# A change to a kernel

A Trainium2 kernel in Tile. Each change is traced through the code before it is run; then its result is given, and at the end why.

## The inputs

From the reference program:

~~~python
kernel_name = 'mk_cond_seq_d1_seqx_r2_b22e02'
~~~

The reference program's inputs, by name, type and shape:

~~~text
x: float32 [2, 2048, 576]
cond_1152: float32 [2, 576]
L0_cond_W_qkv: float32 [576, 1728]
L0_cond_b_qkv: float32 [1728]
L0_cond_W_proj: float32 [576, 576]
L0_cond_b_proj: float32 [576]
L0_cond_W_fc1: float32 [576, 2304]
L0_cond_b_fc1: float32 [2304]
L0_cond_W_fc2: float32 [2304, 576]
L0_cond_b_fc2: float32 [576]
L0_cond_W_ada: float32 [576, 3456]
L0_cond_b_ada: float32 [3456]
~~~

## The kernel

This version passes the check below. Parts that the changes do not touch are left out, as marked.

~~~python
import math
from contextlib import ExitStack
import concourse.bass as bass
import concourse.tile as tile
from concourse import mybir
from concourse.bass import ds, ts
from concourse.masks import make_identity
from concourse._compat import with_exitstack
F32 = mybir.dt.float32
AF = mybir.ActivationFunctionType
ALU = mybir.AluOpType
AX = mybir.AxisListType
PSUM = bass.MemoryType.PSUM
DRAM = bass.MemoryType.DRAM
P = 128
EPS = 1e-06
@with_exitstack
def dit_block_kernel(
    ctx: ExitStack,
    tc: tile.TileContext,
    x: bass.AP,
    cond: bass.AP,
# ... lines 23 to 33 left out
):
    nc = tc.nc
    B, L, C = x.shape
    H = 16
    D = C // H
    FF = w_fc1.shape[1]
    SCALE = D ** (-0.5)
    KC = (C + P - 1) // P
    KL = C - (KC - 1) * P
    CP = KC * P
    QB = 512
    NQB = L // QB
    TB = QB // P
    HA = D + 1
    NF = FF // P
    C2 = C // 2
    HALF = L // 2
    NG = HALF // (2 * P)
    def seq(ins):
        return tc.keep_in_program_order(ins)
    def rows(kc):
        return P if kc < KC - 1 else KL + 1
    def pieces(w):
        return w[0 : (KC - 1) * P].rearrange("(kc p) n -> p kc n", p=P), w[(KC - 1) * P : C]
    const = ctx.enter_context(tc.tile_pool(name="const", bufs=1))
    scratch = ctx.enter_context(tc.tile_pool(name="scratch", bufs=1, space=DRAM))
    qk_d = [scratch.tile([2 * C, L], F32, name=f"qk_d{b}") for b in range(B)]
    v_d = [scratch.tile([L, H * HA], F32, name=f"v_d{b}") for b in range(B)]
    wpr_d = [scratch.tile([C + 1, C], F32, name=f"wpr_d{b}") for b in range(B)]
    w2_d = [scratch.tile([FF, C], F32, name=f"w2_d{b}") for b in range(B)]
    gb_d = [scratch.tile([C], F32, name=f"gb_d{b}") for b in range(B)]
    NB = B * NQB
    o_d = [scratch.tile([C, QB], F32, name=f"o_d{k}") for k in range(NB)]
    sum_d = [scratch.tile([H, QB], F32, name=f"sum_d{k}") for k in range(NB)]
    rec_d = [scratch.tile([H, QB], F32, name=f"rec_d{k}") for k in range(NB)]
    m_d = [scratch.tile([P, TB], F32, name=f"m_d{u}") for u in range(NB * H)]
    ident = const.tile([P, P], F32, name="ident")
    make_identity(nc, ident)
    qscale = const.tile([P, 1], F32, name="qscale")
    nc.vector.memset(qscale, 1.0)
    nc.vector.memset(qscale[0:64, :], SCALE)
    mod = const.tile([P, 4, KC, B], F32, name="mod")
    nc.vector.memset(mod, 0.0)
    nc.vector.memset(mod[KL : KL + 1, :, KC - 1, :], 1.0)
    def stats_of(pool, src, mv, name):
        st = pool.tile([P, 2, nc.vector.BN_STATS_DIM], F32, tag="st", name=f"st_{name}", bufs=4)
        for n in range(2):
            seq(nc.vector.bn_stats(out=st[:, n, :], in_=src[:, ts(n, C2)]))
        seq(nc.vector.bn_aggr(out=mv, in_=st))
    def rstd_of(pool, mvs, name):
        n = mvs.shape[1]
        rs = pool.tile([P, TB], F32, tag="rs", name=f"rs_{name}", bufs=2)
        y = rs[:, :n]
        v = pool.tile([P, TB], F32, tag="va", name=f"va_{name}", bufs=2)[:, :n]
        t = pool.tile([P, TB], F32, tag="te", name=f"te_{name}", bufs=2)[:, :n]
        whole = lambda a: a.bitcast(mybir.dt.int32)
        seq(nc.vector.tensor_scalar_add(v, mvs[:, :, 1], EPS))
        seq(nc.vector.tensor_single_scalar(whole(t), whole(v), 1, op=ALU.arith_shift_right))
# ... lines 92 to 96 left out
        for _ in range(3):
# ... lines 98 to 100 left out
        nm = pool.tile([P, TB], F32, tag="nm", name=f"nm_{name}", bufs=2)
# ... lines 102 to 106 left out
        return rs, nm
    def modulated(dst, pt, norm, kc, b, on_act):
        sc, sh = (mod[:, 2 * norm + i, kc, b : b + 1] for i in range(2))
        if on_act:
            seq(nc.scalar.activation(dst, pt, AF.Identity, bias=sh, scale=sc))
        else:
            seq(nc.vector.tensor_scalar(dst, pt, sc, sh, op0=ALU.mult, op1=ALU.add))
    with ExitStack() as front:
        enter = front.enter_context
        ps_w = enter(tc.tile_pool(name="ps_w", bufs=3, space=PSUM))
        ps_b = enter(tc.tile_pool(name="ps_b", bufs=2, space=PSUM))
        def wide(name):
            return ps_w.tile([P, 2, 512], F32, tag="w", name=name)
        def bank(name):
            return ps_b.tile([P, 512], F32, tag="b", name=name)
        evp = enter(tc.tile_pool(name="ev", bufs=4))
        wq_p = enter(tc.tile_pool(name="wqkv", bufs=1))
        hp = enter(tc.tile_pool(name="h", bufs=2))
        lnp = enter(tc.tile_pool(name="ln", bufs=4))
        ap = enter(tc.tile_pool(name="ada", bufs=1))
        awp = enter(tc.tile_pool(name="ada_w", bufs=2))
        wgp = enter(tc.tile_pool(name="wg", bufs=3))
        c_in = ap.tile([B, CP], F32, name="c_in")
        nc.vector.memset(c_in, 0.0)
        nc.vector.memset(c_in[:, C : C + 1], 1.0)
        c_raw = ap.tile([B, C], F32, name="c_raw")
        seq(nc.sync.dma_start(out=c_raw, in_=cond))
        def load_ada(part):
            cols = ts(part, C)
            wa = awp.tile([P, KC, C], F32, tag="wa", name=f"wa_{part}")
            main, last = pieces(w_ada)
            seq(nc.sync.dma_start(out=wa[:, 0 : KC - 1, :], in_=main[:, :, cols]))
            seq(nc.sync.dma_start(out=wa[0:KL, KC - 1, :], in_=last[:, cols]))
            seq(nc.sync.dma_start(out=wa[KL : KL + 1, KC - 1, :], in_=b_ada[cols].unsqueeze(0)))
            return wa
        def queries_keys_values(b, tb):
            mvs = lnp.tile([P, TB, nc.vector.BN_AGGR_DIM], F32, tag="mv", name=f"mv_{b}_{tb}", bufs=2)
            xts, xns = [], []
            for i in range(TB):
                xt = lnp.tile([P, C], F32, tag="xt", name=f"xt_{b}_{tb}_{i}", bufs=8)
# ... lines 147 to 152 left out
            for i in range(TB):
                xn = lnp.tile([P, CP], F32, tag="xn", name=f"xn_{b}_{tb}_{i}", bufs=6)
# ... lines 155 to 163 left out
            hT = hp.tile([P, KC, QB], F32, tag="hT", name=f"hT_{b}_{tb}")
# ... lines 165 to 170 left out
            for m in range(2 * C // P):
# ... lines 172 to 182 left out
                ev = evp.tile([P, QB], F32, tag="ev", name=f"ev_{b}_{tb}_{m}")
# ... lines 184 to 191 left out
            for i in range(TB):
# ... lines 193 to 205 left out
                vt = evp.tile([P, H, HA], F32, tag="vt", name=f"vt_{b}_{t}", bufs=3)
# ... lines 207 to 219 left out
        w_in = wq_p.tile([P, KC, 3 * C], F32, name="w_in")
        main, last = pieces(w_qkv)
# ... lines 222 to 230 left out
        pt = bank("pt_c")
        for kc in range(KC):
            seq(nc.tensor.transpose(pt[:, ts(kc, B)], c_in[:, ts(kc, P)], ident[:B, :B]))
        cT = ap.tile([P, KC, B], F32, name="cT")
        seq(nc.vector.tensor_copy(cT.rearrange("p k b -> p (k b)"), pt[:, 0 : KC * B]))
        c_bc = ap.tile([P, B, KC, P], F32, name="c_bc")
# ... lines 237 to 268 left out
        def gates(part, made):
            wa = was.pop(part)
            for b in range(B):
# ... lines 272 to 283 left out
                g = ap.tile([P, C], F32, name=f"gate_{part}_{b}")
# ... lines 285 to 291 left out
        def gated(jobs):
            ws = []
            def load(i):
                src, rows_, n = jobs[i][:3]
                w = wgp.tile([P, 3, C], F32, tag="wg_in", name=f"wgi_{i}")
                seq(nc.gpsimd.dma_start(out=w[:rows_, :n, :], in_=src))
                ws.append(w)
# ... lines 299 to 302 left out
            for i, (_, rows_, n, gs, dsts) in enumerate(jobs):
                if i + 2 < len(jobs):
                    load(i + 2)
                for b in range(B):
                    wg = wgp.tile([P, 3, C], F32, tag="wg", name=f"wg_{i}_{b}")
# ... lines 308 to 316 left out
        def later():
# ... lines 318 to 329 left out
            half = [ap.tile([P, C], F32, name=f"half_{b}") for b in range(B)]
            for b in range(B):
                seq(nc.vector.tensor_scalar_mul(half[b], g2[b], 0.5))
                r = ap.tile([1, C], F32, name=f"b2_{b}")
# ... lines 334 to 375 left out
        for _ in rest:
            pass
    NU = NB * H
    with ExitStack() as main_part:
        pool = lambda name, bufs, **kw: main_part.enter_context(
            tc.tile_pool(name=name, bufs=bufs, **kw)
# ... lines 382 to 387 left out
        np_ = pool("n", 2)
        bp = pool("blk", 2)
        mp = pool("mlp", 2)
        xp = pool("xn", 4)
        class Unit:
            def __init__(self, u):
                self.u = u
                self.blk, self.h = divmod(u, H)
                self.b, self.qb = divmod(self.blk, NQB)
                self.es = {}
            def load_keys(self):
                u, b, h = self.u, self.b, self.h
                self.kT = kp.tile([P, HALF], F32, tag="kT", name=f"kT_{u}")
                self.qT = kp.tile([P, QB], F32, tag="qT", name=f"qT_{u}")
                for i in range(2):
                    at = ds(64 * i, D)
                    seq(
                        nc.sync.dma_start(
                            out=self.kT[at, :], in_=qk_d[b][ds(C + h * D, D), ts(i, HALF)]
                        )
                    )
                    seq(
                        nc.sync.dma_start(
                            out=self.qT[at, :], in_=qk_d[b][ds(h * D, D), ts(self.qb, QB)]
                        )
                    )
            def load_values(self):
                self.v = kp.tile([P, L // P * HA + 64 - HA], F32, tag="v", name=f"v_{self.u}")
                nt = L // P * HA
                seq(nc.vector.memset(self.v[:, nt:], 0.0))
                seq(
                    nc.sync.dma_start(
                        out=self.v[:, :nt].rearrange("p (t e) -> p t e", e=HA),
                        in_=v_d[self.b].rearrange("(t p) e -> p t e", p=P)[
                            :, :, ds(self.h * HA, HA)
                        ],
                    )
                )
            def scores(self, g):
                e = ep.tile([P, 2, 2, QB], F32, tag="e", name=f"e_{self.u}_{g}")
                self.es[g] = e
                tiles = []
                for j in range(2):
                    s = ps_s.tile([P, 2, 512], F32, tag="s", name=f"s_{self.u}_{g}_{j}")
                    for i in range(2):
                        at = ds(64 * i, D)
                        for c in range(2):
                            seq(
                                nc.tensor.matmul(
                                    s[ts(c, 64), i, :],
                                    lhsT=self.kT[at, ds((2 * g + j) * P + 64 * c, 64)],
                                    rhs=self.qT[at, :],
                                    start=True,
                                    stop=True,
                                )
                            )
                    tiles.append(s)
                return tiles
            def keep(self, g, tiles):
                for j, s in enumerate(tiles):
                    seq(nc.scalar.copy(self.es[g][:, j], s))
            def maxima(self, g):
                e = self.es[g].rearrange("p j i n -> p (j i n)")
                top = lambda out, x, y: seq(nc.vector.tensor_max(out, x, y))
                if g == 0:
                    return
                if g == 1:
                    self.acc = np_.tile([P, 4 * QB], F32, tag="acc", name=f"acc_{self.u}", bufs=1)
                    top(self.acc, self.es[0].rearrange("p j i n -> p (j i n)"), e)
                    return
                a = self.acc
                if g < NG - 1:
                    top(a, a, e)
                    return
                h = 2 * QB
                top(a[:, :h], a[:, :h], a[:, h:])
                top(a[:, :QB], a[:, :QB], a[:, QB:h])
                top(a[:, h:], e[:, :h], e[:, h:])
                top(a[:, h : h + QB], a[:, h : h + QB], a[:, h + QB :])
                self.am = a[:, :QB]
                top(self.am, a[:, :QB], a[:, h : h + QB])
            def turn(self):
                self.pt = bank(f"mt_{self.u}").rearrange("p (i n) -> p i n", i=TB)
                for i in range(TB):
                    seq(
                        nc.tensor.transpose(
                            self.pt[:, i, :],
                            self.am.rearrange("p (n i) -> p i n", i=TB)[:, i, :],
                            ident,
                        )
                    )
            def across(self):
                mx = np_.tile([P, TB], F32, tag="mx", name=f"mx_{self.u}")
                seq(nc.vector.tensor_reduce(out=mx, in_=self.pt, op=ALU.max, axis=AX.X))
                seq(nc.sync.dma_start(out=m_d[self.u], in_=mx))
                self.m = np_.tile([P, QB], F32, tag="m", name=f"m_{self.u}")
                flat = m_d[self.u].rearrange("p i -> (p i)")
                seq(nc.sync.dma_start(out=self.m, in_=flat.partition_broadcast(P)))
            def less(self, g):
                e = self.es[g].rearrange("p j i n -> p (j i) n")
                m = self.m.unsqueeze(1).to_broadcast([P, 4, QB])
                seq(nc.vector.tensor_sub(e, e, m))
            def exps(self, g):
                e = self.es[g].rearrange("p j i n -> p (j i n)")
                seq(nc.scalar.activation(e, e, AF.Exp))
            def weigh(self, g):
                if g == 0:
                    self.av = ps_v.tile([P, 2, 512], F32, tag="av", name=f"av_{self.u}")
                e = self.es.pop(g)
                for j in range(2):
                    for r in range(2):
                        for i in range(2):
                            c = 2 * g + j
                            seq(
                                nc.tensor.matmul(
                                    self.av[ts(i, 64), r, :],
                                    lhsT=self.v[ts(r, 64), ds((c + i * (HALF // P)) * HA, 64)],
                                    rhs=e[ts(r, 64), j, i, :],
                                    start=(c == 0),
                                    stop=(c == HALF // P - 1),
                                )
                            )
            def take(self):
                self.up = np_.tile([P, QB], F32, tag="up", name=f"up_{self.u}", bufs=1)
                seq(nc.scalar.copy(self.up, self.av[:, 0, :]))
                seq(nc.vector.tensor_add(self.up, self.up, self.av[:, 1, :]))
            def store(self):
                o = np_.tile([P, QB], F32, tag="o", name=f"o_{self.u}", bufs=1)
                seq(nc.scalar.copy(o[:HA, :], self.up[64 : 64 + HA, :]))
                seq(nc.vector.tensor_add(o[:HA, :], o[:HA, :], self.up[:HA, :]))
                seq(nc.sync.dma_start(out=o_d[self.blk][ts(self.h, D), :], in_=o[1:HA, :]))
                seq(nc.sync.dma_start(out=sum_d[self.blk][ds(self.h, 1), :], in_=o[0:1, :]))
        NT3 = 3
        state = {"wpr": None, "turn": 0}
        flat_rows = lambda t: t.rearrange("h (a x) -> (h a) x", x=H * QB // P)
        def bank(name):
            return ps_f.tile([P, 512], F32, tag="f", name=name)
        def room(name):
            if not state["busy"]:
                state["turn"] += 1
                if state["turn"] % 3:
                    t = ps_s.tile([P, 2, 512], F32, tag="s", name=name)
                    return [t[:, n, :] for n in range(2)]
            return [bank(f"{name}_{n}") for n in range(2)]
        def load_cols(key, w, bias, lo, n):
            t = mp.tile([P, KC, 2 * P], F32, tag="w1", name=f"w1_{key}_{lo}")
            main, last = pieces(w)
            cols = ds(lo, n)
            seq(nc.gpsimd.dma_start(out=t[:, 0 : KC - 1, :n], in_=main[:, :, cols]))
            seq(nc.gpsimd.dma_start(out=t[0:KL, KC - 1, :n], in_=last[:, cols]))
            seq(
                nc.gpsimd.dma_start(out=t[KL : KL + 1, KC - 1, :n], in_=bias[cols].unsqueeze(0))
            )
            return t
        def load_square(key, src):
            if state["wpr"] is None or state["wpr"][0] != key:
                t = bp.tile([P, KC, C], F32, tag="wpr", name=f"wpr_{key}", bufs=1)
                rest, bias = src
                main = rest[0 : (KC - 1) * P].rearrange("(kc p) n -> p kc n", p=P)
                seq(nc.gpsimd.dma_start(out=t[:, 0 : KC - 1, :], in_=main))
                seq(nc.gpsimd.dma_start(out=t[0:KL, KC - 1, :], in_=rest[(KC - 1) * P : C]))
                seq(nc.gpsimd.dma_start(out=t[KL : KL + 1, KC - 1, :], in_=bias))
                state["wpr"] = (key, t)
            return state["wpr"][1]
        def load_x(key, b, qb):
            xs = []
            for i in range(TB):
                t = bp.tile([P, C], F32, tag="x2", name=f"x2_{key}_{i}", bufs=6)
                seq(nc.gpsimd.dma_start(out=t, in_=x[b, ts(qb * TB + i, P), :]))
                xs.append(t)
            return xs
        def normed(key, xs, mvs):
            xns, by = [], []
            def make(lo, hi):
                if not by:
                    by.extend(rstd_of(bp, mvs, key))
                rs, nm = by
                for i in range(lo, hi):
                    xn = xp.tile([P, CP], F32, tag="xn", name=f"xn_{key}_{i}")
                    seq(nc.vector.memset(xn[:, C:CP], 0.0))
                    seq(
                        nc.scalar.activation(
                            xn[:, 0:C], xs[i], AF.Identity,
                            bias=nm[:, i : i + 1], scale=rs[:, i : i + 1],
                        )
                    )
                    xns.append(xn)
            half = TB // 2
            return xns, [lambda: make(0, half), lambda: make(half, TB)]
        def turned(key, xns, norm, b):
            h2 = bp.tile([P, KC, QB], F32, tag="big", name=f"h_{key}")
            state["h"] = h2
            for kc in range(0, KC, 2):
                n = min(2, KC - kc)
                pt = room(f"pt_{key}_{kc}")
                for j in range(n):
                    for i in range(TB):
                        seq(
                            nc.tensor.transpose(
                                pt[j][:, ts(i, P)], xns[i][:, ts(kc + j, P)], ident
                            )
                        )
                def take(kc=kc, n=n, pt=pt):
                    for j in range(n):
                        modulated(h2[:, kc + j, :], pt[j], norm, kc + j, b, True)
                yield 0.5 * n, take
        made = {}
        def tokens(b, tb):
            key = f"q{b}_{tb}"
            xs = load_x(key, b, tb)
            mvs = bp.tile([P, TB, nc.vector.BN_AGGR_DIM], F32, tag="mv", name=f"mv_{key}")
            yield
            yield
            for i in range(0, TB, 2):
                stats_of(bp, xs[i], mvs[:, i, :], f"{key}_{i}")
                stats_of(bp, xs[i + 1], mvs[:, i + 1, :], f"{key}_{i + 1}")
                yield
            made[key], steps = normed(key, xs, mvs)
            for f in steps:
                f()
                yield
        def projections(b, tb):
            key = f"q{b}_{tb}"
            wv = load_square("v", (w_qkv[:, 2 * C :], b_qkv[2 * C :].unsqueeze(0)))
            pairs = [(m, min(2, 2 * C // P - m)) for m in range(0, 2 * C // P, 2)]
            ws = {m: load_cols(key, w_qkv, b_qkv, m * P, n * P) for m, n in pairs[:2]}
            yield from turned(key, made.pop(key), 0, b)
            hT = state["h"]
            for at, (m, n) in enumerate(pairs):
                w = ws.pop(m)
                ev = mp.tile([P, 2, QB], F32, tag="gT", name=f"ev_{key}_{m}", bufs=5)
                for j in range(n):
                    if j == 0:
                        pq = room(f"pq_{key}_{m}") if not state["busy"] else [bank(f"pq_{key}_{m}")]
                    elif len(pq) == j:
                        pq.append(bank(f"pq_{key}_{m}_{j}"))
                    for kc in range(KC):
                        seq(
                            nc.tensor.matmul(
                                pq[j],
                                lhsT=w[: rows(kc), kc, ts(j, P)],
                                rhs=hT[: rows(kc), kc, :],
                                start=(kc == 0),
                                stop=(kc == KC - 1),
                            )
                        )
                    def take(m=m, n=n, j=j, src=pq[j], ev=ev):
                        by = SCALE if m + j < C // P else qscale if m + j == C // P else 1.0
                        seq(nc.scalar.activation(ev[:, j, :], src, AF.Copy, scale=by))
                        if j == n - 1:
                            to = qk_d[b][ds(m * P, n * P), ts(tb, QB)]
                            seq(
                                nc.gpsimd.dma_start(
                                    out=to.rearrange("(j p) q -> p j q", p=P), in_=ev[:, :n, :]
                                )
                            )
                    if j == n - 1 and at + 2 < len(pairs):
                        m2, n2 = pairs[at + 2]
                        ws[m2] = load_cols(key, w_qkv, b_qkv, m2 * P, n2 * P)
                    yield 4.27, take
            for i in range(TB):
                pv = room(f"pv_{key}_{i}")
                for n in range(2):
                    for kc in range(KC):
                        seq(
                            nc.tensor.matmul(
                                pv[n][:, :C2],
                                lhsT=hT[: rows(kc), kc, ts(i, P)],
                                rhs=wv[: rows(kc), kc, ts(n, C2)],
                                start=(kc == 0),
                                stop=(kc == KC - 1),
                            )
                        )
                def take(i=i, pv=pv):
                    t = mp.tile([P, 2 * QB], F32, tag="gT", name=f"vt_{key}_{i}", bufs=5)
                    vt = t[:, : H * HA].rearrange("p (n h e) -> p n h e", n=2, h=H // 2)
                    seq(nc.vector.memset(vt[:, :, :, 0:1], 1.0))
                    for n in range(2):
                        src = pv[n][:, :C2].rearrange("p (h d) -> p h d", d=D)
                        seq(nc.scalar.copy(vt[:, n, :, 1:HA], src))
                    seq(
                        nc.gpsimd.dma_start(
                            out=v_d[b][ts(tb * TB + i, P), :], in_=t[:, : H * HA]
                        )
                    )
                if i == TB - 1 and tb == NQB - 1:
                    squares(0)
                yield 4.95, take
        outs = {}
        later = []
        def flush():
            for f in later:
                f()
            later.clear()
        def squares(k):
            b = k // NQB
            return load_square(f"p{b}", (wpr_d[b][0:C], wpr_d[b][C : C + 1]))
        def gather(k):
            sums = bp.tile([P, H * QB // P], F32, tag="sums", name=f"sums_{k}")
            seq(nc.gpsimd.dma_start(out=sums, in_=flat_rows(sum_d[k])))
            oT = bp.tile([P, KC, QB], F32, tag="big", name=f"oT_{k}")
# ... lines 689 to 699 left out
            seq(nc.vector.reciprocal(sums, sums))
            seq(nc.gpsimd.dma_start(out=flat_rows(rec_d[k]), in_=sums))
            yield
            recs = []
            for kc in range(KC + 2):
                if kc < KC:
                    m = P if kc < KC - 1 else KL
                    r = bp.tile([P, C], F32, tag="r", name=f"r_{k}_{kc}", bufs=3)[:, :QB]
                    f = kc * P
                    while f < kc * P + m:
                        n = min(D - f % D, kc * P + m - f)
                        seq(
                            nc.sync.dma_start(
                                out=r[ds(f - kc * P, n), :],
                                in_=rec_d[k][f // D, :].partition_broadcast(n),
                            )
                        )
# ... lines 717 to 722 left out
        begun = {}
        def load_w1(k, f):
            return load_cols(f"b{k}", w_fc1, b_fc1, f * P, 2 * P)
        def begin(k):
            b, qb = divmod(k, NQB)
            oT = outs.pop(k)
            wpr = squares(k)
            x2s = load_x(f"b{k}", b, qb)
            w1s = {f: load_w1(k, f) for f in (0, 2)}
            gb = bp.tile([P, C], F32, tag="r", name=f"gb_{k}", bufs=3)
            seq(nc.gpsimd.dma_start(out=gb, in_=gb_d[b].partition_broadcast(P)))
            mvs = bp.tile([P, TB, nc.vector.BN_AGGR_DIM], F32, tag="mv", name=f"mv2_{k}")
            xns, steps = normed(f"b{k}", x2s, mvs)
            begun[k] = (x2s, w1s, xns, steps, gb)
            for i in range(TB):
                po = room(f"po_{k}_{i}")
                for n in range(2):
                    for kc in range(KC):
                        seq(
                            nc.tensor.matmul(
                                po[n][:, :C2],
                                lhsT=oT[: rows(kc), kc, ts(i, P)],
                                rhs=wpr[: rows(kc), kc, ts(n, C2)],
                                start=(kc == 0),
                                stop=(kc == KC - 1),
                            )
                        )
                def residual(i=i, po=po):
                    for n in range(2):
                        to = x2s[i][:, ts(n, C2)]
                        seq(nc.vector.tensor_add(to, po[n][:, :C2], to))
                    stats_of(bp, x2s[i], mvs[:, i, :], f"2_{k}_{i}")
                yield 4.95, residual
            if k + 1 < NB and (k + 1) // NQB != b:
                squares(k + 1)
        def block(k):
            b, qb = divmod(k, NQB)
            if k not in begun:
                yield from begin(k)
                for f in begun[k][3]:
                    yield 0.0, f
            x2s, w1s, xns, _, gb = begun.pop(k)
            extra = [
                lambda i=i: seq(nc.vector.tensor_add(x2s[i], x2s[i], gb)) for i in range(TB)
            ]
            w2m = w2_d[b].rearrange("(f p) n -> p f n", p=P)
            w2s = {}
            def load_w2(f):
                t = mp.tile([P, 2, C], F32, tag="w2", name=f"w2_{k}_{f}", bufs=NF // NT3 // 2)
                seq(nc.gpsimd.dma_start(out=t, in_=w2m[:, f : f + 2, :]))
                w2s[f] = t
            for f in range(0, NF // NT3, 2):
                load_w2(f)
            yield from turned(f"b{k}", xns, 1, b)
            h2 = state["h"]
            per = NF // NT3
            gTs = {}
            def up_to(f):
                w1 = w1s.pop(f)
                gT = mp.tile([P, 2, QB], F32, tag="gT", name=f"gT_{k}_{f}", bufs=5)
                gTs[f] = gT
                pf = [] if state["busy"] else room(f"pf_{k}_{f}")
                for j in range(2):
                    if len(pf) == j:
                        pf.append(bank(f"pf_{k}_{f}_{j}"))
                    for kc in range(KC):
                        seq(
                            nc.tensor.matmul(
                                pf[j],
                                lhsT=w1[: rows(kc), kc, ts(j, P)],
                                rhs=h2[: rows(kc), kc, :],
                                start=(kc == 0),
                                stop=(kc == KC - 1),
                            )
                        )
                    def first(j=j, src=pf[j]):
                        seq(nc.scalar.copy(gT[:, j, :], src))
                        if j == 0:
                            if extra:
                                extra.pop(0)()
                            return
                        t = mp.tile([P, 2, QB], F32, tag="th", name=f"th_{k}_{f}", bufs=1)
                        seq(nc.scalar.activation(t, gT, AF.Square, scale=0.044715**0.5))
                        seq(
                            nc.vector.scalar_tensor_tensor(
                                t, t, 1.0, gT, op0=ALU.add, op1=ALU.mult
                            )
                        )
                        def second():
                            seq(nc.scalar.activation(t, t, AF.Tanh, scale=(2.0 / math.pi) ** 0.5))
                            seq(
                                nc.vector.scalar_tensor_tensor(
                                    gT, t, 1.0, gT, op0=ALU.add, op1=ALU.mult
                                )
                            )
                        later.append(second)
                    if j == 1 and f + 4 < NF:
                        w1s[f + 4] = load_w1(k, f + 4)
                    yield 4.27, first
            def down(part):
                f0 = part * per
                for i in range(TB):
                    py = room(f"py_{k}_{part}_{i}")
                    for n in range(2):
                        for j in range(per):
                            f = f0 + j
                            seq(
                                nc.tensor.matmul(
                                    py[n][:, :C2],
                                    lhsT=gTs[f - f % 2][:, f % 2, ts(i, P)],
                                    rhs=w2s[f - f % 2][:, f % 2, ts(n, C2)],
                                    start=(j == 0),
                                    stop=(j == per - 1),
                                )
                            )
                    def add(i=i, py=py):
                        for n in range(2):
                            to = x2s[i][:, ts(n, C2)]
                            seq(nc.vector.tensor_add(to, py[n][:, :C2], to))
                        if part == NT3 - 1:
                            seq(
                                nc.gpsimd.dma_start(
                                    out=out[b, ts(qb * TB + i, P), :], in_=x2s[i]
                                )
                            )
                    if i == TB - 1:
                        for f in range(f0 + per, min(NF, f0 + 2 * per), 2):
                            load_w2(f)
                    yield 5.94, add
            for f in range(0, NF, 2):
                yield from up_to(f)
                if f and f % per == 0:
                    yield from down(f // per - 1)
            flush()
            last = down(NT3 - 1)
            yield next(last)
            yield next(last)
            steps = []
            if len(work) > 1 and work[1][2] == k + 1 and work[1][0] is None:
                yield from begin(k + 1)
                steps = list(begun[k + 1][3])
            for cost, add in last:
                def both(add=add, f=steps.pop(0) if steps else None):
                    add()
                    if f is not None:
                        f()
                yield cost, both
        units = [Unit(u) for u in range(NU)]
        AHEAD = NG + 3
        RATE = 2.66
        work = [[tokens(1, tb), projections(1, tb), None] for tb in range(NQB)]
        credit = 12.0
        state["busy"] = True
        units[0].load_keys()
        while work[0][0] is not None:
            if next(work[0][0], 0) == 0:
                work[0][0] = None
        def advance():
            for item in work[:2]:
                if item[0] is not None:
                    if next(item[0], 0) == 0:
                        item[0] = None
                    return
        def fill(floor):
            nonlocal credit
            credit = min(credit + RATE, 20.0)
            advance()
            while work and credit > floor:
                if work[0][0] is not None:
                    break
                step = next(work[0][1], None)
                if step is None:
                    work.pop(0)
                    continue
                credit -= step[0]
                return step
            return 0.0, None
        turning = None
        for G in range(-AHEAD, NU * NG + 1):
            u, g = divmod(G, NG)
            su, sg = divmod(G + AHEAD, NG)
            if sg == 1 and su + 1 < NU:
                units[su + 1].load_keys()
            if g == 1 and -1 <= u and u + 1 < NU:
                units[u + 1].load_values()
            tiles = units[su].scores(sg) if su < NU else None
            if tiles:
                units[su].keep(sg, tiles)
            cost, done = fill(-8.0 if G < 0 or g % 2 == 0 else RATE)
            lu, lg = divmod(G + 1, NG)
            if 0 <= G + 1 < NU * NG:
                units[lu].less(lg)
                units[lu].exps(lg)
            if tiles:
                units[su].maxima(sg)
                if sg == NG - 1:
                    turning = units[su]
            flush()
            if done is not None:
                done()
            if 0 <= G < NU * NG:
                units[u].weigh(g)
            if turning is not None and sg != NG - 1:
                turning.turn()
                turning.across()
                turning = None
            if 0 <= G < NU * NG and g == NG - 1:
                units[u].take()
                def store(done=units[u]):
                    done.store()
                    if done.h == H - 1:
                        k = done.blk
                        work.append([gather(k), block(k), k])
                later.append(store)
        state["busy"] = False
        while work:
            credit = 8.0
            flush()
            while work[0][0] is not None:
                advance()
            _, done = fill(0.0)
            if done is not None:
                done()
_INS = [
    "x",
# ... lines 948 to 959 left out
_OUTS = [((2, 2048, 576), "float32")]
def kernel(**inputs):
# ... lines 962 to 968 left out
    for name in _INS:
        a = _np.ascontiguousarray(inputs[name])
        arrays[f"in_{name}_dram"] = a
        args.append(
            nc.dram_tensor(
# ... lines 974 to 976 left out
    for i, (shape, dtype) in enumerate(_OUTS):
        dt = _mybir.dt.from_np(_np.dtype(dtype))
        args.append(nc.dram_tensor(f"out_{i}_dram", shape, dt, kind="ExternalOutput").ap())
# ... lines 980 to 985 left out
~~~

## The check

Each version is built for the chip and then run in the instruction-level simulator with its race detector on. The run must end, and the outputs must be finite and agree with the reference within bounds. A version can fail by a data race, a semaphore race, a deadlock, NaN or inf, wrong values, a read of memory that it has not written, or a refusal by the build. The simulator fills memory that was never written with NaN and refuses most reads of bytes that still belong to an earlier tile. Tile gives a tile its slot at its first write; tiles of one tag take their slots in the order in which the code first writes them, while other ready work may be reordered; a deadlock over slots is found when the kernel is built. The race detector takes semaphore waits and drains, with what follows from them, as order. Queue order serves between TensorE's matmuls and transposes, except in the row-tile case below; on another engine it does not order a compute instruction's write after an earlier compute instruction's read, whatever the distance. It also counts as data races, when nothing orders them, two engines on one PSUM bank and 32-partition quadrant, reads included; two matmuls from different row tiles of one tiling mode into one bank and quadrant; and two Pool instructions in which different Q7 cores both read or both write the same 16 partitions, the cores being counted from each operand's start partition. A wait on an engine's compute instruction covers its earlier compute instructions. Most reads of SBUF or PSUM bytes last written under another tensor's name are refused, padding included.

## Change 1, to the kernel above

~~~diff
--- before.py
+++ after.py
@@ -447,25 +447,18 @@
                 for j, s in enumerate(tiles):
                     seq(nc.scalar.copy(self.es[g][:, j], s))
             def maxima(self, g):
-                e = self.es[g].rearrange("p j i n -> p (j i n)")
+                one, two = (self.es[g][:, j].rearrange("p i n -> p (i n)") for j in range(2))
                 top = lambda out, x, y: seq(nc.vector.tensor_max(out, x, y))
                 if g == 0:
-                    return
-                if g == 1:
-                    self.acc = np_.tile([P, 4 * QB], F32, tag="acc", name=f"acc_{self.u}", bufs=1)
-                    top(self.acc, self.es[0].rearrange("p j i n -> p (j i n)"), e)
+                    self.acc = np_.tile([P, 2 * QB], F32, tag="acc", name=f"acc_{self.u}", bufs=1)
+                    top(self.acc, one, two)
                     return
                 a = self.acc
-                if g < NG - 1:
-                    top(a, a, e)
-                    return
-                h = 2 * QB
-                top(a[:, :h], a[:, :h], a[:, h:])
-                top(a[:, :QB], a[:, :QB], a[:, QB:h])
-                top(a[:, h:], e[:, :h], e[:, h:])
-                top(a[:, h : h + QB], a[:, h : h + QB], a[:, h + QB :])
-                self.am = a[:, :QB]
-                top(self.am, a[:, :QB], a[:, h : h + QB])
+                top(a, a, one)
+                top(a, a, two)
+                if g == NG - 1:
+                    self.am = a[:, :QB]
+                    top(self.am, a[:, :QB], a[:, QB:])
             def turn(self):
                 self.pt = bank(f"mt_{self.u}").rearrange("p (i n) -> p i n", i=TB)
                 for i in range(TB):
@@ -522,13 +515,13 @@
         flat_rows = lambda t: t.rearrange("h (a x) -> (h a) x", x=H * QB // P)
         def bank(name):
             return ps_f.tile([P, 512], F32, tag="f", name=name)
-        def room(name):
+        def room(name, n=2):
             if not state["busy"]:
                 state["turn"] += 1
                 if state["turn"] % 3:
                     t = ps_s.tile([P, 2, 512], F32, tag="s", name=name)
-                    return [t[:, n, :] for n in range(2)]
-            return [bank(f"{name}_{n}") for n in range(2)]
+                    return [t[:, i, :] for i in range(2)]
+            return [bank(f"{name}_{i}") for i in range(n)]
         def load_cols(key, w, bias, lo, n):
             t = mp.tile([P, KC, 2 * P], F32, tag="w1", name=f"w1_{key}_{lo}")
             main, last = pieces(w)
@@ -552,7 +545,7 @@
         def load_x(key, b, qb):
             xs = []
             for i in range(TB):
-                t = bp.tile([P, C], F32, tag="x2", name=f"x2_{key}_{i}", bufs=6)
+                t = bp.tile([P, C], F32, tag="x2", name=f"x2_{key}_{i}", bufs=8)
                 seq(nc.gpsimd.dma_start(out=t, in_=x[b, ts(qb * TB + i, P), :]))
                 xs.append(t)
             return xs
@@ -576,21 +569,18 @@
             return xns, [lambda: make(0, half), lambda: make(half, TB)]
         def turned(key, xns, norm, b):
             h2 = bp.tile([P, KC, QB], F32, tag="big", name=f"h_{key}")
-            state["h"] = h2
-            for kc in range(0, KC, 2):
-                n = min(2, KC - kc)
-                pt = room(f"pt_{key}_{kc}")
-                for j in range(n):
-                    for i in range(TB):
-                        seq(
-                            nc.tensor.transpose(
-                                pt[j][:, ts(i, P)], xns[i][:, ts(kc + j, P)], ident
-                            )
-                        )
-                def take(kc=kc, n=n, pt=pt):
-                    for j in range(n):
-                        modulated(h2[:, kc + j, :], pt[j], norm, kc + j, b, True)
-                yield 0.5 * n, take
+            def piece(kc):
+                pt = room(f"pt_{key}_{kc}", 1)[0]
+                for i in range(TB):
+                    seq(nc.tensor.transpose(pt[:, ts(i, P)], xns[i][:, ts(kc, P)], ident))
+                return 0.5, lambda: modulated(h2[:, kc, :], pt, norm, kc, b, True)
+            return h2, [lambda kc=kc: piece(kc) for kc in range(KC)]
+        lights = []
+        ready = {}
+        def lit(alone=False):
+            while lights:
+                cost, take = lights.pop(0)()
+                yield cost if lights or not alone else 1.0, take
         made = {}
         def tokens(b, tb):
             key = f"q{b}_{tb}"
@@ -611,41 +601,15 @@
             wv = load_square("v", (w_qkv[:, 2 * C :], b_qkv[2 * C :].unsqueeze(0)))
             pairs = [(m, min(2, 2 * C // P - m)) for m in range(0, 2 * C // P, 2)]
             ws = {m: load_cols(key, w_qkv, b_qkv, m * P, n * P) for m, n in pairs[:2]}
-            yield from turned(key, made.pop(key), 0, b)
-            hT = state["h"]
-            for at, (m, n) in enumerate(pairs):
-                w = ws.pop(m)
-                ev = mp.tile([P, 2, QB], F32, tag="gT", name=f"ev_{key}_{m}", bufs=5)
-                for j in range(n):
-                    if j == 0:
-                        pq = room(f"pq_{key}_{m}") if not state["busy"] else [bank(f"pq_{key}_{m}")]
-                    elif len(pq) == j:
-                        pq.append(bank(f"pq_{key}_{m}_{j}"))
-                    for kc in range(KC):
-                        seq(
-                            nc.tensor.matmul(
-                                pq[j],
-                                lhsT=w[: rows(kc), kc, ts(j, P)],
-                                rhs=hT[: rows(kc), kc, :],
-                                start=(kc == 0),
-                                stop=(kc == KC - 1),
-                            )
-                        )
-                    def take(m=m, n=n, j=j, src=pq[j], ev=ev):
-                        by = SCALE if m + j < C // P else qscale if m + j == C // P else 1.0
-                        seq(nc.scalar.activation(ev[:, j, :], src, AF.Copy, scale=by))
-                        if j == n - 1:
-                            to = qk_d[b][ds(m * P, n * P), ts(tb, QB)]
-                            seq(
-                                nc.gpsimd.dma_start(
-                                    out=to.rearrange("(j p) q -> p j q", p=P), in_=ev[:, :n, :]
-                                )
-                            )
-                    if j == n - 1 and at + 2 < len(pairs):
-                        m2, n2 = pairs[at + 2]
-                        ws[m2] = load_cols(key, w_qkv, b_qkv, m2 * P, n2 * P)
-                    yield 4.27, take
-            for i in range(TB):
+            if key not in ready:
+                ready[key] = turned(key, made.pop(key), 0, b)
+                lights.extend(ready[key][1])
+            last = tb == NQB - 1
+            yield from lit(last)
+            hT = ready.pop(key)[0]
+            def next_ready():
+                return len(work) > 1 and work[1][0] is None
+            def values(i):
                 pv = room(f"pv_{key}_{i}")
                 for n in range(2):
                     for kc in range(KC):
@@ -658,7 +622,7 @@
                                 stop=(kc == KC - 1),
                             )
                         )
-                def take(i=i, pv=pv):
+                def take():
                     t = mp.tile([P, 2 * QB], F32, tag="gT", name=f"vt_{key}_{i}", bufs=5)
                     vt = t[:, : H * HA].rearrange("p (n h e) -> p n h e", n=2, h=H // 2)
                     seq(nc.vector.memset(vt[:, :, :, 0:1], 1.0))
@@ -670,9 +634,56 @@
                             out=v_d[b][ts(tb * TB + i, P), :], in_=t[:, : H * HA]
                         )
                     )
-                if i == TB - 1 and tb == NQB - 1:
-                    squares(0)
-                yield 4.95, take
+                return 4.95, take
+            if last:
+                for i in range(TB):
+                    step = values(i)
+                    if i == TB - 1:
+                        squares(0)
+                    yield step
+            steps = []
+            for at, (m, n) in enumerate(pairs):
+                w = ws.pop(m)
+                ev = mp.tile([P, 2, QB], F32, tag="gT", name=f"ev_{key}_{m}", bufs=5)
+                for j in range(n):
+                    pq = room(f"pq_{key}_{m}_{j}", 1)[0]
+                    for kc in range(KC):
+                        seq(
+                            nc.tensor.matmul(
+                                pq,
+                                lhsT=w[: rows(kc), kc, ts(j, P)],
+                                rhs=hT[: rows(kc), kc, :],
+                                start=(kc == 0),
+                                stop=(kc == KC - 1),
+                            )
+                        )
+                    def take(m=m, n=n, j=j, src=pq, ev=ev, f=steps.pop(0) if steps else None):
+                        by = SCALE if m + j < C // P else qscale if m + j == C // P else 1.0
+                        seq(nc.scalar.activation(ev[:, j, :], src, AF.Copy, scale=by))
+                        if j == n - 1:
+                            to = qk_d[b][ds(m * P, n * P), ts(tb, QB)]
+                            seq(
+                                nc.gpsimd.dma_start(
+                                    out=to.rearrange("(j p) q -> p j q", p=P), in_=ev[:, :n, :]
+                                )
+                            )
+                        if f is not None:
+                            f()
+                    if j == n - 1 and at + 2 < len(pairs):
+                        m2, n2 = pairs[at + 2]
+                        ws[m2] = load_cols(key, w_qkv, b_qkv, m2 * P, n2 * P)
+                    yield 4.27, take
+                if last and at + 3 == len(pairs) and next_ready():
+                    yield from begin(0)
+                    steps = list(begun[0][1])
+            if last:
+                return
+            for i in range(TB):
+                yield values(i)
+                if i == 0 and next_ready():
+                    to = f"q{b}_{tb + 1}"
+                    ready[to] = turned(to, made.pop(to), 0, b)
+                    lights.extend(ready[to][1])
         outs = {}
         later = []
         def flush():
@@ -704,7 +715,7 @@
             for kc in range(KC + 2):
                 if kc < KC:
                     m = P if kc < KC - 1 else KL
-                    r = bp.tile([P, C], F32, tag="r", name=f"r_{k}_{kc}", bufs=3)[:, :QB]
+                    r = bp.tile([P, QB], F32, tag="r", name=f"r_{k}_{kc}", bufs=3)
                     f = kc * P
                     while f < kc * P + m:
                         n = min(D - f % D, kc * P + m - f)
@@ -728,12 +739,9 @@
             oT = outs.pop(k)
             wpr = squares(k)
             x2s = load_x(f"b{k}", b, qb)
-            w1s = {f: load_w1(k, f) for f in (0, 2)}
-            gb = bp.tile([P, C], F32, tag="r", name=f"gb_{k}", bufs=3)
-            seq(nc.gpsimd.dma_start(out=gb, in_=gb_d[b].partition_broadcast(P)))
             mvs = bp.tile([P, TB, nc.vector.BN_AGGR_DIM], F32, tag="mv", name=f"mv2_{k}")
             xns, steps = normed(f"b{k}", x2s, mvs)
-            begun[k] = (x2s, w1s, xns, steps, gb)
+            begun[k] = (x2s, steps, xns)
             for i in range(TB):
                 po = room(f"po_{k}_{i}")
                 for n in range(2):
@@ -759,12 +767,10 @@
             b, qb = divmod(k, NQB)
             if k not in begun:
                 yield from begin(k)
-                for f in begun[k][3]:
+                for f in begun[k][1]:
                     yield 0.0, f
-            x2s, w1s, xns, _, gb = begun.pop(k)
-            extra = [
-                lambda i=i: seq(nc.vector.tensor_add(x2s[i], x2s[i], gb)) for i in range(TB)
-            ]
+            x2s, _, xns = begun.pop(k)
+            w1s = {f: load_w1(k, f) for f in (0, 2)}
             w2m = w2_d[b].rearrange("(f p) n -> p f n", p=P)
             w2s = {}
             def load_w2(f):
@@ -773,32 +779,38 @@
                 w2s[f] = t
             for f in range(0, NF // NT3, 2):
                 load_w2(f)
-            yield from turned(f"b{k}", xns, 1, b)
-            h2 = state["h"]
+            if k not in ready:
+                ready[k] = turned(f"b{k}", xns, 1, b)
+                lights.extend(ready[k][1])
+            yield from lit()
+            h2 = ready.pop(k)[0]
+            gb = xp.tile([P, CP], F32, tag="xn", name=f"gb_{k}")[:, :C]
+            seq(nc.gpsimd.dma_start(out=gb, in_=gb_d[b].partition_broadcast(P)))
+            extra = [
+                lambda i=i: seq(nc.vector.tensor_add(x2s[i], x2s[i], gb)) for i in range(TB)
+            ]
             per = NF // NT3
             gTs = {}
             def up_to(f):
                 w1 = w1s.pop(f)
                 gT = mp.tile([P, 2, QB], F32, tag="gT", name=f"gT_{k}_{f}", bufs=5)
                 gTs[f] = gT
-                pf = [] if state["busy"] else room(f"pf_{k}_{f}")
                 for j in range(2):
-                    if len(pf) == j:
-                        pf.append(bank(f"pf_{k}_{f}_{j}"))
+                    pf = room(f"pf_{k}_{f}_{j}", 1)[0]
                     for kc in range(KC):
                         seq(
                             nc.tensor.matmul(
-                                pf[j],
+                                pf,
                                 lhsT=w1[: rows(kc), kc, ts(j, P)],
                                 rhs=h2[: rows(kc), kc, :],
                                 start=(kc == 0),
                                 stop=(kc == KC - 1),
                             )
                         )
-                    def first(j=j, src=pf[j]):
+                    def first(j=j, src=pf):
                         seq(nc.scalar.copy(gT[:, j, :], src))
                         if j == 0:
-                            if extra:
+                            if f and extra:
                                 extra.pop(0)()
                             return
                         t = mp.tile([P, 2, QB], F32, tag="th", name=f"th_{k}_{f}", bufs=1)
@@ -853,25 +865,26 @@
                 yield from up_to(f)
                 if f and f % per == 0:
                     yield from down(f // per - 1)
-            flush()
-            last = down(NT3 - 1)
-            yield next(last)
-            yield next(last)
             steps = []
             if len(work) > 1 and work[1][2] == k + 1 and work[1][0] is None:
                 yield from begin(k + 1)
-                steps = list(begun[k + 1][3])
-            for cost, add in last:
+                steps = list(begun[k + 1][1])
+            flush()
+            ahead = bool(steps)
+            for i, (cost, add) in enumerate(down(NT3 - 1)):
                 def both(add=add, f=steps.pop(0) if steps else None):
                     add()
                     if f is not None:
                         f()
                 yield cost, both
+                if i == 1 and ahead:
+                    ready[k + 1] = turned(f"b{k + 1}", begun[k + 1][2], 1, (k + 1) // NQB)
+                    lights.extend(ready[k + 1][1])
         units = [Unit(u) for u in range(NU)]
         AHEAD = NG + 3
         RATE = 2.66
         work = [[tokens(1, tb), projections(1, tb), None] for tb in range(NQB)]
-        credit = 12.0
+        credit = -50.0
         state["busy"] = True
         units[0].load_keys()
         while work[0][0] is not None:
@@ -887,7 +900,8 @@
             nonlocal credit
             credit = min(credit + RATE, 20.0)
             advance()
-            while work and credit > floor:
+            cost, dones = 0.0, []
+            while work and credit > floor and len(dones) < 2 and cost < 1.0:
                 if work[0][0] is not None:
                     break
                 step = next(work[0][1], None)
@@ -895,9 +909,9 @@
                     work.pop(0)
                     continue
                 credit -= step[0]
-                return step
-            return 0.0, None
-        turning = None
+                cost += step[0]
+                dones.append(step[1])
+            return cost, dones
         for G in range(-AHEAD, NU * NG + 1):
             u, g = divmod(G, NG)
             su, sg = divmod(G + AHEAD, NG)
@@ -908,24 +922,31 @@
             tiles = units[su].scores(sg) if su < NU else None
             if tiles:
                 units[su].keep(sg, tiles)
-            cost, done = fill(-8.0 if G < 0 or g % 2 == 0 else RATE)
+            cu, cg = divmod(G - 1 + AHEAD, NG)
+            chain = cg == NG - 1 and 0 <= cu < NU
+            cost, dones = fill(99.0 if chain else -99.0 if G < 0 or g % 2 == 0 else RATE)
+            if g % 2 and not dones:
+                for _ in range(1 if chain else 2):
+                    if lights:
+                        cost, done = lights.pop(0)()
+                        credit -= cost
+                        dones.append(done)
             lu, lg = divmod(G + 1, NG)
+            if tiles and lg == 0:
+                units[su].maxima(sg)
             if 0 <= G + 1 < NU * NG:
                 units[lu].less(lg)
                 units[lu].exps(lg)
-            if tiles:
-                units[su].maxima(sg)
-                if sg == NG - 1:
-                    turning = units[su]
-            flush()
-            if done is not None:
-                done()
             if 0 <= G < NU * NG:
                 units[u].weigh(g)
-            if turning is not None and sg != NG - 1:
-                turning.turn()
-                turning.across()
-                turning = None
+            if chain:
+                units[cu].turn()
+                units[cu].across()
+            if tiles and lg != 0:
+                units[su].maxima(sg)
+            flush()
+            for done in dones:
+                done()
             if 0 <= G < NU * NG and g == NG - 1:
                 units[u].take()
                 def store(done=units[u]):
@@ -940,8 +961,10 @@
             flush()
             while work[0][0] is not None:
                 advance()
-            _, done = fill(0.0)
-            if done is not None:
+            _, dones = fill(0.0)
+            if lights and not dones[0:1]:
+                dones.append(lights.pop(0)()[1])
+            for done in dones:
                 done()
 _INS = [
     "x",
~~~

### Trace

1. Hunks, in the diff's order.
- `maxima`: `acc` (tag `acc`, bufs 1) shrinks from 4*QB to 2*QB and is made at g == 0.
- `room`: gains `n`; outside `busy` it still takes an `s` tile on two turns of three.
- `load_x`: tag `x2` goes from 6 to 8 bufs.
- `turned`: returns the tile (tag `big`) and a list of `piece` closures, each with one bank. `lights`, `ready` and `lit` are new.
- `projections`: uses `lit`, puts values first for the last tb, one bank per j, and calls `begin(0)` inside it.
- `gather`: `r` becomes [P, QB].
- `begin`: drops `w1s` and `gb`; `block` makes them, with `gb` under tag `xn`.
- `up_to`: one bank per j; `extra` only for f > 0.
- Block tail: `begin(k+1)` before the last `down`, then `ready[k+1]`.
- `credit` = -50; `fill` may return two steps; the main loop pops lights, moves `turn`/`across` and `maxima`, and runs `dones` late.

2. Constants: C=576, H=16, D=36, KC=5, KL=64, CP=640, L=2048, NQB=4, TB=4, NG=4, B=2, AHEAD=7. `rows(4)` is 65.

3. Maxima. At g=0 `one` and `two` are [128, 1024], the shape of `acc`. At g=1 and g=2, `top(a, a, one)` and `top(a, a, two)` fold the rest. At g=3 the halves of 512 fold into `a[:, :QB]`, whose columns are the query index in either i. Does the in-place overlap matter? Output and first input start at identical addresses, and `tensor_max` has two tensor sources; the Trainium skill's VectorE page gives such an op no two-port split. All partitions start at 0. The fold is complete.

4. Does the single `acc` buffer meet its next unit safely? The last reader of `am` is `turn`, issued at `chain`, where `cg == NG - 1` for G-1. In that trip sg=0 belongs to the next unit, and its `maxima(0)` writes the new `acc`. AHEAD=7 gives sg=(g+3) mod 4, so sg=0 is g=1 and lg=2; `maxima` then runs in the `lg != 0` branch, after `units[cu].turn()`. The read is issued first. For sg=3, g=0 and lg=1, also late. The case lg=0 is g=3, sg=2. Nothing is skipped or doubled.

5. Space. `acc` loses 4096 B, `x2` gains 2*2304=4608 B, and `r` loses 3*256=768 B. The net change is -256 B; `gb` reuses an `xn` slot of 2560 B. SBUF does not grow.

6. Slots of `big` (bufs 2 from `bp`). For tb=0 the first tile is `h_q1_0`; the next, `h_q1_1`, is written only after `values(0)` of tb=0, with one other tile live. `oT_0` can start only when work[1] is its gather, hence with tb=3 at work[0], and it takes the slot of tb=2, whose readers are already issued. No cycle is visible here; gather's body is partly left out.

7. Now `fill` with `lit`. The loop is `while work and credit > floor and len(dones) < 2 and cost < 1.0`. A step's PE instructions are issued by `next(work[0][1], None)`; its closing action, such as `modulated(h2[:, kc, :], pt, ...)`, goes into `dones` and is issued only after `fill` returns, by `for done in dones: done()`. Previously `fill` returned after one step, so each `take` ran before the generator resumed. Question: can a second step in one `fill` read what the first step's `take` has yet to write?

8. Two lights together are harmless: `piece(kc)` reads `xns`, in `projections` already issued by `tokens`, and writes its own bank. A light followed by a matmul step is different. The guard is `yield cost if lights or not alone else 1.0, take`. With `alone` false, `lights or not alone` is always true, so the last light also yields 0.5. With `alone` true it yields 1.0 and the loop stops.

9. Which callers pass what? `last = tb == NQB - 1` and `yield from lit(last)`: for tb=0, 1 and 2, `alone` is False. `block` calls `lit()`, also False.

10. First trips by hand. The loop before the main one drains `tokens(1, 0)`, so work[0][0] is None. G starts at -7 with floor -99 while G<0 and `chain` is false.
- G=-7: cu=-1, no chain. credit=-47.34. `projections(1, 0)` begins; `key not in ready`, so lights holds 5 pieces. Light 0 yields 0.5, cost 0.5 < 1.0; light 1 yields 0.5, cost 1.0; the loop stops. `dones` write h columns kc=0 and 1.
- G=-6: lights 2 and 3; their `dones` write kc=2 and 3.
- G=-5: cg=1, no chain. Light 4 yields 0.5; cost 0.5, one done, credit about -44 > -99. The loop asks for another step.

11. That second `next` resumes `lit` with `lights` empty; it returns, and `hT = ready.pop(key)[0]` runs. At at=0, j=0 the matmuls are issued for kc 0..4. The kc=4 one takes `rhs=hT[: rows(kc), kc, :]`, that is `hT[:65, 4, :]`. The only writer of that column, light 4's `modulated`, sits in `dones` and has not been issued.

12. Could the main loop have popped light 4 earlier, with its done run? At G=-7, g=1 and `dones` is not empty; at G=-6, g=2 is even. So `if g % 2 and not dones` takes none, and the count of five stands. Could Tile put the write first? Dependencies follow the order in which instructions are issued by the code; here the matmul read comes first and the later `modulated` becomes a write after that read. No edge makes the read wait for data.

13. What do the bytes hold? The tile has its slot from kc=0's write. `h_q1_0` is the first `big` tile of the main part, so column 4 holds bytes never written under this name: either the NaN fill or the remains of the front part's tiles. No memset covers it; the `memset` in `normed` is on `xn`. The read touches memory not yet written for this tile.

14. Does anything stop the build earlier? At this trip two banks of tag `f` are wanted, pt_4 and pq_0. The size of `ps_f` is left out; with two slots both fit, since earlier ones have had their takes issued. Their readers are ScalarE instructions that follow, so no wait cycle shows. The copy for kc=4 reads PSUM and writes SBUF, legal for ScalarE.

15. Remaining places. `block`'s `lit()` has the same exposure: when its fifth light is taken by `fill`, `up_to(0)` may read `h2[:65, 4, :]` in the same call. For the last tb, 1.0 on the final light closes it. For `ready[k + 1]` after i == 1, the two `f` steps ran in the `dones` of i=0 and i=1, so `xns` has four entries.

16. Weighing: the read in step 11 is certain on every schedule, because the issuing order itself is wrong, and it comes in the third main trip. If those bytes count only as NaN fill, NaN would follow in qk_d; a refused read is met first. The forecast is a read of unwritten or earlier-owned memory.

Verdict before the run: it reads memory that it has not written, or goes out of bounds (chance of passing: 5 in 100).

### Result

The version read memory that it had not written, or went out of bounds.

~~~text
RuntimeError: Attempt to read data for sbuf tensor h_q1_0_1625 (id: 210) accessed memory that's potentially conflicting with
  - wa_3_595 (line 136, id: 66)
~~~

## Trying a fix

Step 11 found it: `h_q1_0` in the message is the tile whose column 4 the first projection matmul reads, and `wa_3` (line 136) is the earlier owner of those bytes. The final light must end its `fill` call for every caller, `block` included, so `lit` is the place.

~~~diff
--- before.py
+++ after.py
@@ -578,8 +578,8 @@
         lights = []
         ready = {}
-        def lit(alone=False):
+        def lit():
             while lights:
                 cost, take = lights.pop(0)()
-                yield cost if lights or not alone else 1.0, take
+                yield cost if lights else 1.0, take
         made = {}
         def tokens(b, tb):
@@ -606,5 +606,5 @@
                 lights.extend(ready[key][1])
             last = tb == NQB - 1
-            yield from lit(last)
+            yield from lit()
             hT = ready.pop(key)[0]
             def next_ready():
~~~

The final light now brings `cost` to at least 1.0, so its `modulated` is issued before the generator resumes with a matmul. Lights popped outside `fill` already finish in their own trip. Each block or projection, except that of the last tb, may spend 0.5 more credit, shifting a few steps; two banks still serve two lights. Left-out lines of `gather` and pool sizes leave some risk of a hidden slot deadlock or race, but the printed orders look sound. Chance of passing: 85 in 100.

The patched version passed the check.

The pass bears out the cause, though the patched version was not run on a chip. The patch cures the order and keeps the change, giving up that the final light can share a `fill` call with the step after it. "column 4 the first projection matmul reads" is inexact: the kc=0 matmul reads column 0, the kc=4 one column 4. That two banks suffice rests on the unprinted size of `ps_f`. `block` is mended through `lit`; nothing tested it alone.

## Why change 1 failed

Tile takes dependencies from the order in which the code issues instructions, so a read issued before its write gets no wait for that data. The check's rule on bytes that still belong to an earlier tile then refuses the read. Before the change, `fill` returned after a single step and its closing action ran before the generator resumed, which protected the same lines.

A chip would be harmed too: no wait brings the data, and the sums take stale bytes.

The trace in hindsight. Steps 9 to 11 decided it: which callers leave `alone` false, five lights taken as 2+2+1, and the second `next` inside one `fill`. The recount agrees: credit -47.34 at the first trip, about -44 at the third, cost 0.5, and `acc` -4096, `x2` +4608, `r` -768 give -256 bytes.

Step 3 is inexact where it gives the calls `top(a, a, one)` and `top(a, a, two)` to g=1 and g=2 only: they run at g=3 too, before the halves fold; its conclusion stands. The result settles step 13's doubt between NaN fill and front-part remains: it was the remains. Step 14 rested on the unprinted size of `ps_f`; the run got past the build. Step 15's same exposure in `block` is real by the code but no run showed it; in the patched version `lit()` ends with 1.0 there too.

To carry over. When a scheduling loop changes from one generator step per call to several, with closing actions deferred until it returns, check each step's reads against the deferred writes of the step before, especially where the cost that stops the loop depends on a flag.
